# A change to a kernel

A Trainium2 kernel in Tile for eight cores. Each change is traced through the code before it is run; then its result is given, and at the end why.

## The inputs

From the reference program:

~~~python
kernel_name = 'mk_conv_preact_d1_conv_nhwc64_9be2af'
_drawn_inputs = setup_float32
def setup_float32(seed: int = 0):
    np.random.seed(seed)
    _w = jnp.asarray
    def _rec_inputs():
        import jax
        import jax.numpy as jnp
        _gk = jax.random.key(0)
        x = -0.0001246 + 0.9999 * jax.random.normal(jax.random.fold_in(_gk, 1), (8192, 9, 9, 64), jnp.float32)
        return x
    x = _rec_inputs()
    def _L0_conv_setup():
        import jax, jax.numpy as jnp
        import numpy as np
        WS, STRIDE, GRID, HW = (3, 2, 4, 9)
        HEADS, HEAD_DIM, DIM = (4, 16, 64)
        INNER = HEADS * HEAD_DIM
        BATCH = 8192
        _RI = (np.arange(GRID) * STRIDE)[:, None] + np.arange(WS)[None, :]
        _coords = np.array([[x, y] for x in range(WS) for y in range(WS)])
        _REL = _coords[None, :, :] - _coords[:, None, :] + (WS - 1)
        key = jax.random.key(0)
        ks = jax.random.split(key, 6)
        return {'x': jax.random.normal(ks[0], (BATCH, HW, HW, DIM), jnp.float32), 'w_qkv': jax.random.normal(ks[1], (3 * INNER, DIM), jnp.float32) * 0.05, 'pos_embedding': jax.random.normal(ks[2], (2 * WS - 1, 2 * WS - 1), jnp.float32), 'w1': jax.random.normal(ks[3], (DIM // 2, INNER), jnp.float32) * 0.05, 'b1': jnp.zeros((DIM // 2,), jnp.float32), 'ln_g': jnp.ones((DIM // 2,), jnp.float32), 'ln_b': jnp.zeros((DIM // 2,), jnp.float32), 'w2': jax.random.normal(ks[4], (DIM, DIM // 2), jnp.float32) * 0.05, 'b2': jnp.zeros((DIM,), jnp.float32)}
    _L0_conv_all = _L0_conv_setup()
    _L0_conv_in = {k: v for k, v in _L0_conv_all.items() if k in ('w_qkv', 'pos_embedding', 'w1', 'b1', 'ln_g', 'ln_b', 'w2', 'b2', )}
    del _L0_conv_all
    return {
        "x": x,
        "L0_conv_w_qkv": _L0_conv_in["w_qkv"],
        "L0_conv_pos_embedding": _L0_conv_in["pos_embedding"],
        "L0_conv_w1": _L0_conv_in["w1"],
        "L0_conv_b1": _L0_conv_in["b1"],
        "L0_conv_ln_g": _L0_conv_in["ln_g"],
        "L0_conv_ln_b": _L0_conv_in["ln_b"],
        "L0_conv_w2": _L0_conv_in["w2"],
        "L0_conv_b2": _L0_conv_in["b2"],
    }
def setup_float32(seed=0):
    import zlib
    import numpy as np
    out = dict(_drawn_inputs(seed))
    spreads = {'L0_conv_b1': (0.0, 0.1),
     'L0_conv_ln_g': (1.0, 0.2),
     'L0_conv_ln_b': (0.0, 0.442),
     'L0_conv_b2': (0.0, 0.1)}
    factors = {}
    for name, (base, spread) in spreads.items():
        noise = np.random.default_rng([zlib.crc32(name.encode()), seed]).standard_normal(out[name].shape)
        drawn = base * np.exp(spread * noise) if base else spread * noise
        out[name] = jnp.asarray(drawn.astype(out[name].dtype))
    for name, factor in factors.items():
        out[name] = (out[name] * factor).astype(out[name].dtype)
    return out
def setup_inputs():
    return {k: jnp.asarray(v).astype(jnp.bfloat16) for k, v in setup_float32(0).items()}
~~~

## The kernel

This version passes the check below.

~~~python
import numpy as np
import concourse.bass as bass
from concourse import mybir
from concourse.libnrt import PhysicalAddress
from concourse.replica_groups import get_dma_mask_from_physical, logical_to_physical_core_id
BF = mybir.dt.bfloat16
F32 = mybir.dt.float32
ACT = mybir.ActivationFunctionType
ALU = mybir.AluOpType
AX = mybir.AxisListType
NCORE = 8
T = 128
ROOT = (2, 3) + (4,) * 5
PEER = (2, 3) + (4,) * 7
BLK = 32
LOG_MAX = 27.5
SUM_MAX = 2.0 ** 62
def input_shard_spec():
    return {}
def _consts():
    c = {}
    a = np.arange(128)
    for nb in (2, 3, 4):
        c[f"perm{nb}"] = np.eye(128, dtype=np.float32)[:, :32 * nb]
        c[f"perm{nb}"][:32 * nb] = np.eye(32 * nb)[(16 * nb * (a // 16 % 2) + 16 * (a // 32) + a % 16)[:32 * nb]]
    c["ident"] = np.eye(128, dtype=np.float32)
    p = np.arange(128)
    sec, ch = p // 64, p % 64
    same = (ch[:, None] // 2 == ch[None, :] // 2).astype(np.float32)
    c["gsum0"] = same * (sec[:, None] == 0)
    c["gsum1"] = same
    blk = (p[:, None] // 32 == p[None, :] // 32).astype(np.float32)
    c["mean32"] = blk / 32.0
    c["cent32"] = np.eye(128, dtype=np.float32) - blk / 32.0
    z = np.zeros((108, 16, 64), np.float32)
    for m in range(16):
        for h in range(4):
            z[27 * h:27 * h + 27, m, 16 * h + m] = 1.0
    c["zden"] = z.reshape(108, 1024)
    oh = np.zeros((25, 36, 27), np.float32)
    mk = np.zeros((27, 36), np.float32)
    for gx in range(4):
        for r in range(3):
            for s in range(3):
                col = gx * 9 + r * 3 + s
                for rj in range(3):
                    for sj in range(3):
                        j = rj * 9 + 2 * gx + sj
                        oh[(rj - r + 2) * 5 + (sj - s + 2), col, j] = 1.0
                        mk[j, col] = 1.0
    c["oneh"] = oh.reshape(25, 972)
    c["wmask"] = mk
    c["wneg"] = np.tile((mk - 1.0) * np.float32(1e30), (4, 1)).astype(np.float32)
    return c
def _widen(nc, acc, v):
    nc.vector.tensor_tensor(out=acc, in0=v, in1=acc, op=ALU.max)
    nc.vector.scalar_tensor_tensor(out=acc, in0=v, scalar=-1.0, in1=acc, op0=ALU.mult, op1=ALU.max)
class K:
    pass
def _setup(tc, nc, ins, k, pool, spool, pp, dpool):
    cn = _consts()
    scr = k.px.tile([128, 5184], BF, name="scr", tag="x")
    used = [0]
    def scratch(p, n):
        used[0] += n
        return scr[0:p, used[0] - n:used[0]]
    def const(name, temp=False):
        a = cn[name]
        d = nc.inline_tensor(a, name="cst_" + name)
        t = scratch(*a.shape) if temp else pool.tile(list(a.shape), BF, name="c_" + name)[:]
        nc.gpsimd.dma_start(out=t, in_=d[:, :])
        return t
    k.ident = const("ident")
    k.perm = {nb: const(f"perm{nb}") for nb in (2, 3, 4)}
    k.gsum0 = const("gsum0")
    k.gsum1 = const("gsum1")
    k.mean32 = const("mean32")
    cent = const("cent32", True)
    k.zden = const("zden")
    oneh = const("oneh", True)
    wmask = const("wmask", True)
    wq, w1, w2 = ins["L0_conv_w_qkv"], ins["L0_conv_w1"], ins["L0_conv_w2"]
    wqs = pool.tile([64, 3, 64], BF, name="wqs")
    nc.sync.dma_start(out=wqs[:], in_=wq[:, :].rearrange("(t o) c -> o t c", t=3))
    k.wbd = []
    for t in range(3):
        pt = pp.tile([128, 2, 1024], BF, name="ptw", tag="h")
        nc.tensor.transpose(pt[0:64, 0, 0:64], wqs[:, t, :], k.ident[0:64, 0:64])
        nc.tensor.transpose(pt[64:128, 0, 0:64], wqs[:, t, :], k.ident[0:64, 0:64])
        wb = pool.tile([128, 128], BF, name=f"wbd{t}")
        nc.vector.memset(wb[:], 0.0)
        for z in (0, 64):
            dst, src = wb[z:z + 64, z:z + 64], pt[z:z + 64, 0, 0:64]
            if t < 2:
                dst, src = dst.rearrange("p (d h) -> p h d", h=4), src.rearrange("p (h d) -> p h d", h=4)
            nc.vector.tensor_copy(out=dst, in_=src)
        k.wbd.append(wb)
    w1s = pool.tile([32, 64], BF, name="w1s")
    nc.sync.dma_start(out=w1s[:], in_=w1[:, :])
    pw = pp.tile([128, 2, 512], F32, name="pw1", tag="h")
    nc.tensor.matmul(pw[0:64, 0, 0:32], lhsT=w1s[:], rhs=cent[0:32, 0:32], start=True, stop=True)
    w1r = scratch(64, 288).rearrange("p (r o) -> p r o", o=32)
    nc.vector.tensor_copy(out=w1r, in_=pw[0:64, 0:1, 0:32].to_broadcast([64, 9, 32]))
    dr = dpool.tile([576, 32], BF, name="w1rep")
    nc.sync.dma_start(out=dr[:, :].rearrange("(c r) o -> c r o", r=9), in_=w1r)
    gt = scratch(128, 288).rearrange("p (r o) -> p r o", o=32)
    for hf in range(2):
        nc.sync.dma_start(out=gt[64 * hf:64 * hf + 64], in_=dr[:, :].rearrange("(i p) o -> p i o", p=64))
    k.wrot = pool.tile([128, 17, 32], BF, name="wrot")
    nc.vector.memset(k.wrot[:], 0.0)
    for r in range(9):
        nc.sync.dma_start(out=k.wrot[r:128:9, r:r + 9], in_=gt[r:128:9])
    k.zero = pool.tile([128, 128], BF, name="zero")
    nc.vector.memset(k.zero[:], 0.0)
    k.o2 = pool.tile([128, 17, 256], BF, name="o2")
    nc.vector.memset(k.o2[:].rearrange("p a b -> p (a b)").bitcast(mybir.dt.uint32), 0)
    w2s = pool.tile([64, 32], BF, name="w2s")
    nc.sync.dma_start(out=w2s[:], in_=w2[:, :])
    k.w2bd = pool.tile([128, 256], BF, name="w2bd")
    nc.vector.memset(k.w2bd[:], 0.0)
    pt2 = pp.tile([128, 2, 1024], BF, name="ptw2", tag="h")
    for cl in range(4):
        nc.tensor.transpose(pt2[32 * cl:32 * cl + 32, 0, 0:64], w2s[:], k.ident[0:64, 0:64])
    for cl in range(4):
        nc.vector.tensor_copy(out=k.w2bd[32 * cl:32 * cl + 32, 64 * cl:64 * cl + 64], in_=pt2[32 * cl:32 * cl + 32, 0, 0:64])
    vb = pool.tile([128, 3], BF, name="vb")
    for j, nm in enumerate(("L0_conv_b1", "L0_conv_ln_g", "L0_conv_ln_b")):
        for cl in range(4):
            nc.scalar.dma_start(out=vb[32 * cl:32 * cl + 32, j:j + 1], in_=ins[nm][:].unsqueeze(1))
    pb = pp.tile([128, 2, 512], F32, name="pb", tag="h")
    nc.tensor.matmul(pb[:, 0, 0:1], lhsT=cent, rhs=vb[:, 0:1], start=True, stop=True)
    k.vec = pool.tile([128, 4], F32, name="vec")
    nc.vector.tensor_copy(out=k.vec[:, 0:1], in_=pb[:, 0, 0:1])
    nc.vector.tensor_copy(out=k.vec[:, 1:3], in_=vb[:, 1:3])
    nc.vector.memset(k.vec[:, 3:4], 1e-5)
    k.b1c, k.lng, k.lnb, k.eps = (k.vec[:, j:j + 1] for j in range(4))
    k.b2 = pool.tile([128, 64], BF, name="b2")
    nc.sync.dma_start(out=k.b2[:], in_=ins["L0_conv_b2"][:].unsqueeze(0).to_broadcast([128, 64]))
    pos = pool.tile([25, 1], BF, name="pos")
    nc.sync.dma_start(out=pos[:], in_=ins["L0_conv_pos_embedding"][:, :].rearrange("a b -> (a b)").unsqueeze(1))
    pe = pp.tile([128, 2, 512], F32, name="pe", tag="h")
    for col in range(36):
        nc.tensor.matmul(pe[0:27, 0, col:col + 1], lhsT=oneh[:, 27 * col:27 * col + 27],
                         rhs=pos[:], start=True, stop=True)
    k.biasv = pool.tile([27, 36], F32, name="biasv")
    nc.vector.tensor_copy(out=k.biasv[:], in_=pe[0:27, 0, 0:36])
    ef = pool.tile([27, 36], F32, name="ef")
    nc.scalar.activation(out=ef[:], in_=k.biasv[:], func=ACT.Exp)
    k.expb = pool.tile([108, 36], BF, name="expb")
    eb = pool.tile([27, 36], BF, name="eb")
    nc.vector.tensor_tensor(out=eb[:], in0=ef[:], in1=wmask, op=ALU.mult)
    for h in range(4):
        nc.sync.dma_start(out=k.expb[27 * h:27 * h + 27], in_=eb[:])
    k.lmax = pool.tile([128, 144], F32, name="lmax")
    nc.gpsimd.memset(k.lmax[:], 0.0)
    _widen(nc, k.lmax[0:27, 0:36], k.biasv[:])
    k.flags = pool.tile([1, NCORE * 128], F32, name="flags")
    nc.gpsimd.memset(k.flags[:], 0.0)
    k.flag = pool.tile([128, 1], F32, name="flag")
    k.verdict = pool.tile([1, 1], mybir.dt.int32, name="verdict")
    k.kbd = []
    k.vbd = []
    k.xt = []
    for j in range(2):
        if j == 0:
            kb = pool.tile([128, 216 * 32 + 640], BF, name="kbd")
            nc.gpsimd.memset(kb[:].bitcast(mybir.dt.uint32), 0)
            k.kbd += [kb, kb]
        vb_ = pool.tile([108, 2, 2, 4, 2, 64, 4], BF, name=f"vbd{j}")
        nc.vector.memset(vb_[:].rearrange("p a b c d e f -> p (a b c d e f)").bitcast(mybir.dt.uint32), 0)
        k.vbd.append(vb_)
        x_ = pool.tile([128, 64, T], BF, name=f"xt{j}")
        nc.gpsimd.memset(x_[:, 45:64].rearrange("p a b -> p (a b)").bitcast(mybir.dt.uint32), 0)
        k.xt.append(x_)
    nc.scalar.preload_act_table_set("natural_log_exp_and_others")
    k.blkno = 0
class _Tile:
    def __init__(self, tc, nc, k, t, nblk, xsrc):
        self.tc, self.nc, self.k, self.t, self.xsrc = tc, nc, k, t, xsrc
        self.nblk, self.n = nblk, 32 * nblk
        self.xt = k.xt[t % 2][:].rearrange("p a b -> p (a b)")[:, 0:64 * self.n].rearrange("p (q i) -> p q i", i=self.n)
    def load(self):
        self.x = self.k.px.tile([T, 5184], BF, name="x", tag="x")
        self.nc.sync.dma_start(out=self.x[0:self.n], in_=self.xsrc)
    def transpose(self, u):
        nc, k, n = self.nc, self.k, self.n
        c0 = 16 * u
        nq = min(16, 45 - c0)
        xv = self.x[0:n].rearrange("p (a c) -> p a c", c=64)
        pt = k.pg.tile([128, 2048], BF, name="pt", tag="g")
        for j in range(nq):
            for s in range(2):
                nc.tensor.transpose(pt[64 * s:64 * s + 64, j * 128:j * 128 + n], xv[:, c0 + j + 36 * s, :], k.perm[self.nblk][0:n])
        nc.vector.tensor_copy(out=self.xt[:, c0:c0 + nq, :], in_=pt[:, 0:nq * 128].rearrange("p (a b) -> p a b", b=128)[:, :, 0:n])
    def _stat(self, ps, q, src):
        self.nc.tensor.matmul(ps[:, 0:self.n], lhsT=(self.k.gsum0 if q < 9 else self.k.gsum1), rhs=src, start=(q == 0), stop=(q == 44))
    def mean(self, u):
        nc, k, n = self.nc, self.k, self.n
        if u == 0:
            self.ps = k.pg.tile([128, 1024], F32, name="pstat", tag="g")
        for q in range(8 * u, min(45, 8 * u + 8)):
            self._stat(self.ps, q, self.xt[:, q, :])
        if u == 5:
            self.m = k.psm.tile([128, T], BF, name="m")
            nc.scalar.activation(out=self.m[:, 0:n], in_=self.ps[:, 0:n], func=ACT.Copy, scale=1.0 / 162.0)
    def centre(self, u):
        nc, k, n = self.nc, self.k, self.n
        c0 = 9 * u
        xs = self.xt[:, c0:c0 + 9]
        nc.vector.tensor_tensor(out=xs, in0=xs, in1=self.m[:, None, 0:n].to_broadcast([128, 9, n]), op=ALU.subtract)
        if u < 4:
            dst = self.x[:, 1152 * u:1152 * u + 1152].rearrange("p (q i) -> p q i", i=T)[:, :, 0:n]
        else:
            self.sq = k.psq.tile([128, 9, T], BF, name="sq")
            dst = self.sq[:, :, 0:n]
        nc.gpsimd.tensor_tensor(out=dst, in0=xs, in1=xs, op=ALU.mult)
    def var(self, u):
        nc, k, n = self.nc, self.k, self.n
        if u == 0:
            self.ps = k.pg.tile([128, 1024], F32, name="pstat2", tag="g")
        for q in range(9 * u, 9 * u + 9):
            self._stat(self.ps, q, self.x[:, 128 * q:128 * q + n] if q < 36 else self.sq[:, q - 36, 0:n])
        if u == 4:
            lv = k.psm.tile([128, T], F32, name="lv")
            nc.scalar.activation(out=lv[:, 0:n], in_=self.ps[:, 0:n], func=ACT.Ln, scale=1.0 / 162.0, bias=k.eps)
            self.rs = k.psm.tile([128, T], BF, name="rs")
            nc.scalar.activation(out=self.rs[:, 0:n], in_=lv[:, 0:n], func=ACT.Exp, scale=-0.5)
    def norm(self, u):
        xs = self.xt[:, 9 * u:9 * u + 9]
        self.nc.vector.tensor_tensor(out=xs, in0=xs, in1=self.rs[:, None, 0:self.n].to_broadcast([128, 9, self.n]), op=ALU.mult)
    def reload(self):
        self.r = self.k.px.tile([T, 5184], BF, name="xr", tag="x")
        self.nc.sync.dma_start(out=self.r[0:self.n], in_=self.xsrc)
    def bias2(self, u):
        n = self.n
        xv = self.r[0:n].rearrange("p (a c) -> p a c", c=64)[:, 27 * u:27 * u + 27]
        self.nc.gpsimd.tensor_tensor(out=xv, in0=xv, in1=self.k.b2[0:n, None, :].to_broadcast([n, 27, 64]), op=ALU.add)
    def gelu(self, lo=0, hi=None):
        nc, k = self.nc, self.k
        hi = hi or self.n
        gf = self.g[:, lo:hi].rearrange("p a b -> p (a b)")
        nc.scalar.activation(out=gf, in_=gf, func=ACT.Gelu, scale=k.lng, bias=k.lnb)
        nc.scalar.preload_act_table_set("natural_log_exp_and_others")
    def out(self, u, lo=0, hi=None):
        nc, k = self.nc, self.k
        hi = hi or self.n
        xv = self.r[lo:hi].rearrange("p (y x c) -> p y x c", x=9, c=64)
        pt = k.pg.tile([128, 1024], F32, name="pw2", tag="g")
        pt = pt[lo:hi]
        if u < 5:
            for ex in range(4):
                nc.tensor.matmul(pt[:, 256 * ex:256 * ex + 256], lhsT=self.g[:, lo:hi, 5 * u + ex], rhs=k.w2bd[:], start=True, stop=True)
            ny = 2 if u < 4 else 1
            dst = xv[:, 2 * u:2 * u + ny, 0:8].rearrange("p y (a b) c -> p y a (b c)", b=2)
            src = pt.rearrange("p (a y f) -> p y a f", a=4, y=2)[:, 0:ny]
            nc.vector.tensor_tensor(out=dst, in0=src, in1=dst, op=ALU.add)
        else:
            w2 = k.w2bd[:].rearrange("p (y x c) -> p y x c", y=2, x=2)[:, :, 0, :]
            for ey in range(4):
                nc.tensor.matmul(pt[:, 128 * ey:128 * ey + 128].rearrange("p (a b) -> p a b", b=64),
                                 lhsT=self.g[:, lo:hi, 5 * ey + 4], rhs=w2, start=True, stop=True)
            nc.tensor.matmul(pt[:, 512:576], lhsT=self.g[:, lo:hi, 24], rhs=w2[:, 0], start=True, stop=True)
            dst = xv[:, :, 8, :]
            nc.vector.tensor_tensor(out=dst, in0=pt[:, 0:576].rearrange("p (a b) -> p a b", b=64), in1=dst, op=ALU.add)
SG = (3, 3, 3, 3, 2, 2)
class _Block:
    def __init__(self, nc, k, tl, B, b):
        self.nc, self.k, self.tl, self.b = nc, k, tl, b
        self.kbd, self.vbd = k.kbd[B % 2], k.vbd[B % 2]
    def qk(self, u):
        nc, k = self.nc, self.k
        if u == 0:
            self.q = k.pq.tile([128, 45, 32], BF, name="q")
            self.kk = k.pk.tile([128, 45, 32], BF, name="k")
        xb = self.tl.xt[:, 0:45].rearrange("p q (m b n) -> p q m b n", m=2, n=16)[:, :, :, self.b]
        pt = k.pg.tile([128, 2, 512], F32, name="pqk", tag="g")
        jobs = (((0, 0), (0, 15)), ((1, 0), (1, 15)), ((1, 30), (0, 30)))[u]
        for bank, (which, c0) in enumerate(jobs):
            nc.tensor.matmul(pt[:, bank, 0:480].rearrange("p (q m n) -> p q m n", m=2, n=16), lhsT=k.wbd[which][:],
                             rhs=xb[:, c0:c0 + 15], start=True, stop=True)
        qd, kd = (z[:].rearrange("p (a q) i -> p a (q i)", a=3) for z in (self.q, self.kk))
        if u == 0:
            nc.scalar.activation(out=qd[:, 0:2], in_=pt[:, :, 0:480], func=ACT.Copy)
        elif u == 1:
            nc.vector.tensor_copy(out=kd[:, 0:2], in_=pt[:, :, 0:480])
        else:
            nc.vector.tensor_copy(out=kd[:, 2], in_=pt[:, 0, 0:480])
            nc.scalar.activation(out=qd[:, 2], in_=pt[:, 1, 0:480], func=ACT.Copy)
    def kdiag(self):
        kd = self.kbd[:, 0:216 * 32].rearrange("p (g h f) -> p g h f", g=2, h=4)
        kf = self.kk[:].rearrange("p q i -> p (q i)")
        for h in range(4):
            src = kf[h:128:4, 0:864]
            src = bass.AP(tensor=src.tensor, offset=src.offset, ap=[list(src.ap[0]), [576, 2], [1, 864]])
            self.nc.sync.dma_start(out=kd[h:128:4, :, h], in_=src)
    def v(self, u, dve):
        nc, k = self.nc, self.k
        if u == 0:
            self.vs = k.pv.tile([90, 4, 2, 64, 4], BF, name="vs")
        M = 128 if self.tl.nblk == 4 else 90
        xp = self.tl.xt[:, 0:M // 2].rearrange("p q (m i) -> p (q m) i", m=2)
        pt = k.pg.tile([128, 1024], F32, name="pv", tag="g")
        pv = pt[:].rearrange("p (a s c f) -> p a s c f", a=2, s=2, c=4)
        for j in range(8):
            nc.tensor.matmul(pv[0:M, j // 4, :, j % 4], lhsT=xp[:, :, 16 * self.b + 8 * u + j], rhs=k.wbd[2][:], start=True, stop=True)
        dst, src = self.vs[:, 2 * u:2 * u + 2].rearrange("p a s f c -> p (a s) c f"), pv[0:90].rearrange("p a s c f -> p (a s) c f")
        if dve:
            nc.vector.tensor_copy(out=dst, in_=src)
        else:
            nc.scalar.activation(out=dst, in_=src, func=ACT.Copy)
    def vdiag(self):
        for gyy in range(2):
            for h in range(4):
                for im in range(2):
                    s0 = 36 * gyy + im
                    self.nc.sync.dma_start(
                        out=self.vbd[27 * h:27 * h + 27, im, gyy].rearrange("p a s f c -> p (a s) (f c)")[:, :, 64 * h:64 * h + 64],
                        in_=self.vs[s0:s0 + 53:2].rearrange("p a s f c -> p (a s) (f c)")[:, :, 64 * h:64 * h + 64])
    def _scores(self, u):
        nc, k = self.nc, self.k
        if u == 0:
            self.p = k.pp_.tile([108, 16, 2, 144], BF, name="p")
        n0, nn = sum(SG[:u]), SG[u]
        qv = self.q[:].rearrange("p (y x) i -> p y x i", x=9)
        sp = k.pg.tile([128, 2, 512], F32, name="s", tag="g")
        for n in range(nn):
            for im in range(2):
                for gyy in range(2):
                    for s in range(2):
                        img = 16 * im + n0 + n
                        co = ((n * 2 + im) * 2 + gyy) * 36
                        base = qv[64 * s:64 * s + 64, 2 * gyy:2 * gyy + 3, :, img]
                        ap = [list(z) for z in base.ap]
                        rows, cols = ap[1], ap[2]
                        mvap = bass.AP(tensor=base.tensor, offset=base.offset,
                                       ap=[ap[0], [cols[0] * 2, 4], [rows[0], 3], [cols[0], 3]])
                        k0 = gyy * 108 * 32 + img
                        nc.tensor.matmul(sp[:, s, co:co + 36], lhsT=self.kbd[64 * s:64 * s + 64, k0:k0 + 127 * 32 + 1:32],
                                         rhs=mvap, start=True, stop=True)
        return sp, self.p[:, n0:n0 + nn].rearrange("p n m (s f) -> p s (n m) f", s=2), nn
    def score(self, u):
        sp, pv, nn = self._scores(u)
        self.nc.scalar.activation(out=pv, in_=sp[0:108, :, 0:nn * 144].rearrange("p s (a f) -> p s a f", f=72), func=ACT.Exp, scale=0.25)
    def score_shifted(self, u, pool, biasm):
        nc, k = self.nc, self.k
        sp, pv, nn = self._scores(u)
        w = nn * 36
        ts = pool.tile([108, 8 * w], F32, name="ts", tag="ts")
        nc.vector.tensor_scalar(out=ts[:].rearrange("p (s f) -> p s f", s=2), in0=sp[0:108, :, 0:nn * 144], scalar1=0.25, scalar2=None, op0=ALU.mult)
        tv = ts[:].rearrange("p (a f) -> p a f", f=36)
        nc.vector.tensor_tensor(out=tv, in0=tv, in1=biasm[:, None, :].to_broadcast([108, 8 * nn, 36]), op=ALU.add)
        tb = pool.tile([108, 8 * w], BF, name="tb", tag="tb")
        nc.vector.tensor_copy(out=tb[:], in_=ts[:])
        p1 = k.pg.tile([128, 2048], BF, name="p1", tag="g")
        for c in range(8):
            nc.tensor.transpose(p1[0:w, 128 * c:128 * c + 108], tb[:, w * c:w * c + w], k.ident[0:108, 0:108])
        rows = p1[0:w, 0:1024].rearrange("p (c z) -> p c z", c=8)[:, :, 0:108].rearrange("p c (h j) -> p c h j", h=4)
        mx = pool.tile([108, 8, 4], F32, name="mx", tag="mx")
        nc.vector.tensor_reduce(out=mx[0:w], in_=rows, axis=AX.X, op=ALU.max)
        me = pool.tile([108, 8, 4, 27], BF, name="me", tag="me")
        nc.vector.tensor_copy(out=me[0:w], in_=mx[0:w].unsqueeze(3).to_broadcast([w, 8, 4, 27]))
        p2 = k.pg.tile([128, 2048], BF, name="p2", tag="g")
        for c in range(8):
            nc.tensor.transpose(p2[0:108, 128 * c:128 * c + w], me[0:w, c].rearrange("p h j -> p (h j)"), k.ident[0:w, 0:w])
        t8 = ts[:].rearrange("p (c f) -> p c f", c=8)
        nc.vector.tensor_tensor(out=t8, in0=t8, in1=p2[0:108, 0:1024].rearrange("p (c z) -> p c z", c=8)[:, :, 0:w], op=ALU.subtract)
        nc.scalar.activation(out=pv, in_=ts[:].rearrange("p (s a f) -> p s a f", s=2, f=72), func=ACT.Exp)
    def weigh(self, u):
        nc, k = self.nc, self.k
        n0, nn = sum(SG[:u]), SG[u]
        fl = self.p[:, n0:n0 + nn].rearrange("p n m (u f) -> p (n m u) f", f=36)
        nc.vector.tensor_tensor(out=fl, in0=fl, in1=k.expb[:, None, :].to_broadcast([108, nn * 8, 36]), op=ALU.mult)
    def den(self):
        nc, k = self.nc, self.k
        pd = k.pg.tile([128, 1024], F32, name="pden", tag="g")
        for n in range(16):
            for im in range(2):
                nc.tensor.matmul(pd[64 * im:64 * im + 64, 0:144], lhsT=k.zden[:, 64 * n:64 * n + 64], rhs=self.p[:, n, im, :],
                                 start=(n == 0), stop=(n == 15))
        lden = self.lden = k.psm.tile([128, 144], F32, name="lden")
        nc.vector.tensor_scalar(out=lden[:], in0=pd[:, 0:144], scalar1=SUM_MAX, scalar2=1.0 / SUM_MAX, op0=ALU.min, op1=ALU.max)
        nc.scalar.activation(out=lden[:], in_=lden[:], func=ACT.Ln)
        rec = k.psm.tile([128, 144], BF, name="rec")
        nc.scalar.activation(out=rec[:], in_=lden[:], func=ACT.Exp, scale=-1.0)
        self.sd = k.pd.tile([8, 16 * 144], BF, name="recd")
        nc.scalar.dma_start(out=self.sd[:].rearrange("c (n f) -> (c n) f", f=144), in_=rec[:])
    def watch(self):
        _widen(self.nc, self.k.lmax[:], self.lden[:])
    def spread(self):
        k = self.k
        self.rb = k.prb.tile([128, 16, 144], BF, name="rb")
        self.nc.scalar.dma_start(out=self.rb[:].rearrange("p n f -> p (n f)"), in_=self.sd[:].unsqueeze(1).to_broadcast([8, 16, 2304]))
    def av(self, u):
        nc, k = self.nc, self.k
        if u == 0:
            self.o = k.po.tile([128, 9, 16, 16], BF, name="o")
        n0, nn = 6 * u, (6, 6, 4)[u]
        h = nn // 2
        pn = k.pg.tile([128, 2, 512], F32, name="pn", tag="g")
        for n in range(n0, n0 + nn):
            for gy in range(4):
                for im in range(2):
                    co = (n - n0) % h * 144 + gy * 36
                    nc.tensor.matmul(pn[64 * im:64 * im + 64, (n - n0) // h, co:co + 36],
                                     lhsT=self.vbd[:, im, gy % 2, n // 4, gy // 2, :, n % 4],
                                     rhs=self.p[:, n, im, 36 * gy:36 * gy + 36], start=True, stop=True)
        nc.vector.tensor_tensor(out=self.o[:, :, n0:n0 + nn].rearrange("p i (a n) w -> p a (n w) i", a=2),
                                in0=pn[:, :, 0:144 * h].rearrange("p a (w i) -> p a w i", i=9),
                                in1=self.rb[:, n0:n0 + nn].rearrange("p (a n) (w i) -> p a (n w) i", a=2, i=9), op=ALU.mult)
    def rotate(self):
        k = self.k
        for r in range(9):
            self.nc.gpsimd.dma_start(out=k.o2[r:128:9, r:r + 9], in_=self.o[r:128:9].rearrange("p i n w -> p i (n w)"))
    def fold(self):
        nc, k = self.nc, self.k
        self.hp = k.ph.tile([128, 2, 512], F32, name="hp", tag="h")
        for im in range(2):
            z = slice(64 * im, 64 * im + 64)
            nc.tensor.matmul(self.hp[:, im, 0:400], lhsT=k.zero[z], rhs=k.o2[z].rearrange("p a b -> p (a b)")[:, 0:400],
                             start=True, stop=False, skip_group_check=True)
        todo = [[[] for _ in range(4)] for _ in range(2)]
        for im in range(2):
            for j in range(17):
                r, s = divmod((j - im) % 9, 3)
                cls = 2 * (r % 2) + s % 2
                todo[im][cls].append((j, r // 2, s // 2))
        while any(todo[0]) or any(todo[1]):
            for cls in range(4):
                for im in range(2):
                    if not todo[im][cls]:
                        continue
                    j, dr, ds = todo[im][cls].pop(0)
                    hv = self.hp[32 * cls:32 * cls + 32, im, 0:400].rearrange("p (n y x) -> p n y x", y=5, x=5)
                    nc.tensor.matmul(hv[:, :, dr:dr + 4, ds:ds + 4], lhsT=k.wrot[64 * im:64 * im + 64, j],
                                     rhs=k.o2[64 * im:64 * im + 64, j].rearrange("p (n y x) -> p n y x", y=4, x=4),
                                     start=False, stop=not todo[im][cls], skip_group_check=True)
    def square(self):
        nc, k = self.nc, self.k
        self.hs = k.pln.tile([128, 2, 400], BF, name="hs")
        nc.scalar.activation(out=self.hs[:], in_=self.hp[:, :, 0:400], func=ACT.Square, bias=k.b1c)
        self.hc = k.pln.tile([128, 2, 400], BF, name="hc")
        nc.vector.tensor_scalar(out=self.hc[:], in0=self.hp[:, :, 0:400], scalar1=k.b1c, scalar2=None, op0=ALU.add)
    def norm(self):
        nc, k = self.nc, self.k
        for im in range(2):
            nc.tensor.matmul(self.hp[:, im, 0:400], lhsT=k.mean32, rhs=self.hs[:, im], start=True, stop=True)
        nc.scalar.activation(out=self.hp[:, :, 0:400], in_=self.hp[:, :, 0:400], func=ACT.Ln, bias=k.eps)
        rs = k.pln.tile([128, 2, 400], BF, name="hrs")
        nc.scalar.activation(out=rs[:], in_=self.hp[:, :, 0:400], func=ACT.Exp, scale=-0.5)
        if self.b == 0:
            self.tl.g = k.pgl.tile([128, T, 25], BF, name="g")
        gv = self.tl.g[:, 32 * self.b:32 * self.b + 32].rearrange("p (m n) e -> p m (n e)", m=2)
        nc.gpsimd.tensor_tensor(out=gv, in0=self.hc[:], in1=rs[:], op=ALU.mult)
def _pools(tc, es, k):
    def sb(name, bufs):
        return es.enter_context(tc.sbuf_pool(name=name, bufs=bufs))
    k.pc = sb("pc", 1)
    k.px = sb("px", 3)
    k.pq = sb("pq", 1)
    k.pk = sb("pk", 1)
    k.pv = sb("pv", 1)
    k.pp_ = sb("pp", 2)
    k.prb = sb("prb", 1)
    k.po = sb("po", 2)
    k.pgl = sb("pgl", 2)
    k.pln = sb("pln", 1)
    k.psq = sb("psq", 1)
    k.psm = sb("psm", 2)
    k.ph = es.enter_context(tc.psum_pool(name="ph", bufs=1))
    k.pg = es.enter_context(tc.psum_pool(name="pg", bufs=3))
    k.pd = es.enter_context(tc.tile_pool(name="pd", bufs=2, space=bass.MemoryType.DRAM))
def _shifted_pass(tc, nc, ins, k, x2, outf, n):
    with tc.sbuf_pool(name="pz", bufs=1) as pz:
        wneg = nc.inline_tensor(_consts()["wneg"], name="cst_wneg")
        biasm = pz.tile([108, 36], F32, name="biasm")
        neg = pz.tile([108, 36], F32, name="neg")
        nc.sync.dma_start(out=neg[:], in_=wneg[:, :])
        for h in range(4):
            nc.sync.dma_start(out=biasm[27 * h:27 * h + 27], in_=k.biasv[:])
        nc.vector.tensor_tensor(out=biasm[:], in0=biasm[:], in1=neg[:], op=ALU.add)
        with tc.For_i(0, n, 1) as i:
            tl = _Tile(tc, nc, k, 0, 4, x2[bass.ds(i * T, T), :])
            tl.load()
            for fn, nu in ((tl.transpose, 3), (tl.mean, 6), (tl.centre, 5), (tl.var, 5), (tl.norm, 5)):
                for u in range(nu):
                    fn(u)
            for b in range(4):
                bl = _Block(nc, k, tl, b, b)
                for u in range(3):
                    bl.qk(u)
                bl.kdiag()
                for u in range(2):
                    bl.v(u, False)
                bl.vdiag()
                for u in range(6):
                    bl.score_shifted(u, pz, biasm)
                bl.den()
                bl.spread()
                for u in range(3):
                    bl.av(u)
                bl.rotate()
                bl.fold()
                bl.square()
                bl.norm()
            tl.reload()
            for u in range(3):
                tl.bias2(u)
            tl.gelu()
            for u in range(6):
                tl.out(u)
            nc.sync.dma_start(out=outf[bass.ds(i * T, T), :], in_=tl.r[:])
def main_loop(tc, nc, k, sizes, xsrc, groups, send, collect, flags):
    nt, nb = len(sizes), sum(sizes)
    first = [sum(sizes[:t]) for t in range(nt + 1)]
    tl = [_Tile(tc, nc, k, t, sizes[t], xsrc(32 * first[t], 32 * sizes[t])) for t in range(nt)]
    bl = [_Block(nc, k, tl[t], first[t] + b, b) for t in range(nt) for b in range(sizes[t])]
    plan = {}
    def on(B, when, fn):
        plan.setdefault((B, when), []).append(fn)
    def units(fn, us):
        return [lambda u=u: fn(u) for u in us]
    for t in range(nt):
        F, L = first[t], sizes[t]
        if t + 1 < nt:
            f = tl[t + 1]
            work = ([units(f.transpose, range(3))],
                    [[lambda f=f: [f.mean(u) for u in range(6)]], units(f.centre, range(5))],
                    [[lambda f=f: [f.var(u) for u in range(5)]], units(f.norm, range(5))])
            place = {2: (0, 0, 0), 3: (0, 0, 1), 4: (0, 1, 2)}[L]
            for w, b in zip(work, place):
                for part in w:
                    for fn in part:
                        on(F + b, "extra", fn)
        if t + 2 < nt:
            on(F + L - 1, "extra", tl[t + 2].load)
        z, E = tl[t], F + L
        if t < nt - 2:
            on(E + 1, "extra", z.reload)
            for fn in units(z.bias2, range(3)):
                on(E + 2, "extra", fn)
            on(E + 2, "gelu", z.gelu)
            for u in range(6):
                on(E + 3 + u // 3, "extra", lambda z=z, u=u: z.out(u))
            for g, ranks in enumerate(groups[0] if t else groups[1]):
                on(E + 4 + g, "leave", lambda t=t, ranks=ranks: send(t, tl[t].r, 0, tl[t].n, ranks))
        elif t == nt - 2:
            on(E, "extra", z.reload)
            for fn in units(z.bias2, range(3)):
                on(E + 1, "extra", fn)
            on(E + 1, "gelu", z.gelu)
            for u in range(6):
                on(E + 2, "extra", lambda z=z, u=u: z.out(u))
            for g, ranks in enumerate(groups[1]):
                on(E + 2 + g, "leave", lambda t=t, ranks=ranks: send(t, tl[t].r, 0, T, ranks))
        else:
            on(F + 1, "extra", z.reload)
            for fn in units(z.bias2, range(3)):
                on(F + 2, "extra", fn)
            for g, (lo, hi) in enumerate(((0, 64), (64, 96), (96, 128))):
                on(E - 1 + g, "end", lambda z=z, lo=lo, hi=hi: z.gelu(lo, hi))
                for u in range(6):
                    on(E - 1 + g, "end", lambda z=z, u=u, lo=lo, hi=hi: z.out(u, lo, hi))
                on(E - 1 + g, "leave", lambda t=t, lo=lo, hi=hi: send(t, tl[t].r, lo, hi, sum(groups[0], ())))
    f = tl[0]
    f.load()
    tl[1].load()
    for u in range(3):
        f.transpose(u)
    for u in range(6):
        f.mean(u)
    for u in range(5):
        f.centre(u)
    for u in range(5):
        f.var(u)
    for u in range(5):
        f.norm(u)
    for u in range(3):
        bl[0].qk(u)
    bl[0].kdiag()
    for u in range(2):
        bl[0].v(u, False)
    bl[0].vdiag()
    def at(B):
        return bl[B] if 0 <= B < nb else None
    def step(B):
        cur, prv, old, nxt = at(B), at(B - 1), at(B - 2), at(B + 1)
        collect(B, 0)
        for u in range(3):
            if cur:
                cur.score(2 * u)
                cur.score(2 * u + 1)
            if prv:
                prv.av(u)
            if cur:
                cur.weigh(2 * u)
                cur.weigh(2 * u + 1)
        if nxt:
            for u in range(3):
                nxt.qk(u)
            nxt.kdiag()
        collect(B, 1)
        if old:
            old.fold()
            old.square()
        if prv:
            prv.rotate()
        if cur:
            cur.den()
        extra = plan.get((B, "extra"), [])
        gelu = plan.get((B, "gelu"), [])
        work = []
        if nxt:
            work.append(lambda: nxt.v(0, bool(gelu)))
        work += extra[:1]
        if old:
            work.append(old.norm)
        if cur:
            work += [cur.spread, cur.watch]
        work += gelu
        if nxt:
            work += [lambda: nxt.v(1, bool(gelu)), nxt.vdiag]
        work += extra[1:] + plan.get((B, "end"), []) + plan.get((B, "leave"), [])
        for fn in work:
            fn()
    for B in range(nb + 2):
        step(B)
        if B == nb:
            flags()
def _chip_root(arm):
    rank = arm.logical % NCORE
    phys = logical_to_physical_core_id(arm.logical - rank, arm.node_id_4)
    pa = PhysicalAddress.from_phys(phys, node_id=arm.node_id_4)
    return rank, pa, get_dma_mask_from_physical(arm.pa.phys, phys)
def _mask_of(arm, rank):
    src = logical_to_physical_core_id(arm.logical - arm.logical % NCORE + rank, arm.node_id_4)
    dst = logical_to_physical_core_id(arm.logical - arm.logical % NCORE, arm.node_id_4)
    return get_dma_mask_from_physical(src, dst)
FULL = ((0, 1, 2), (3, 4), (5, 6, 7))
SHORT = ((0, 1, 2, 3, 4), (5, 6, 7))
N0, N1 = 32 * sum(ROOT), 32 * sum(PEER)
def _departures():
    nt, nb = len(PEER), sum(PEER)
    d = []
    for t in range(nt - 1):
        E = sum(PEER[:t + 1])
        groups = FULL if 0 < t < nt - 2 else SHORT
        d += [(E + (4 if t < nt - 2 else 2) + g, t, 0, 32 * PEER[t], r) for g, r in enumerate(groups)]
    d += [(nb - 1 + g, nt - 1, lo, hi, sum(FULL, ())) for g, (lo, hi) in enumerate(((0, 64), (64, 96), (96, 128)))]
    return sorted(d)
def _send(tc, cc, sem, t, r, lo, hi, ranks, recv):
    for arm in tc.SwitchCoreId([mybir.EngineType.Pool]):
        rank, pa, mask = _chip_root(arm)
        if rank and rank in ranks:
            cc.remote_dma(recv[t][rank - 1, lo:hi], r[lo:hi], remote_sem=sem, pid=pa.pnc,
                          routing_id=pa.rid, dma_engine_mask=mask)
def _arrived(tc, cc, sem, dest, ranks):
    for arm in tc.SwitchCoreId([mybir.EngineType.Pool]):
        if arm.logical % NCORE == 0:
            inc = sum(bin(_mask_of(arm, r)).count("1") for r in ranks if r)
            cc.wait_inc(sem, inc, acquire=dest)
class _Gather:
    def __init__(self, tc, nc, cc, sems, recv, outf):
        self.tc, self.nc, self.cc, self.sems, self.recv, self.outf = tc, nc, cc, sems, recv, outf
        self.due, self.pend, self.begun = _departures(), [], False
    def arrive(self, until):
        if self.due and not self.begun and self.due[0][0] <= until:
            self.cc.wait_entry_barrier(synchronizes=[self.recv[0][:]])
            self.begun = True
        while self.due and self.due[0][0] <= until:
            _, t, lo, hi, ranks = self.due.pop(0)
            ranks = [r for r in ranks if r]
            _arrived(self.tc, self.cc, self.sems[(t, lo, ranks[0])], [self.recv[t][r - 1, lo:hi] for r in ranks], ranks)
            self.pend += [(t, r, i, min(hi, i + 64)) for r in ranks for i in range(lo, hi, 64)]
    def store(self, n):
        for t, r, a, b in self.pend[:n]:
            row = N0 + (r - 1) * N1 + 32 * sum(PEER[:t])
            self.nc.sync.dma_start(out=self.outf[row + a:row + b, :], in_=self.recv[t][r - 1, a:b])
        del self.pend[:n]
def _send_flags(tc, cc, sem, k, recvf):
    for arm in tc.SwitchCoreId([mybir.EngineType.Pool]):
        rank, pa, mask = _chip_root(arm)
        if rank:
            cc.remote_dma(recvf[rank - 1], k.flag[:], remote_sem=sem, pid=pa.pnc,
                          routing_id=pa.rid, dma_engine_mask=mask)
def _collect_flags(tc, nc, cc, sem, k, recvf):
    _arrived(tc, cc, sem, [recvf[:]], range(1, NCORE))
    nc.gpsimd.dma_start(out=k.flags[:, 128:], in_=recvf[:].rearrange("r p o -> o (r p)"))
    nc.gpsimd.dma_start(out=k.flags[:, 0:128], in_=k.flag[:])
def _flag(nc, k):
    nc.vector.tensor_reduce(out=k.flag[:], in_=k.lmax[:], axis=AX.X, op=ALU.max)
def _verdict(nc, k):
    nc.vector.tensor_reduce(out=k.flag[0:1], in_=k.flags[:], axis=AX.X, op=ALU.max)
    nc.vector.tensor_scalar(out=k.verdict[:], in0=k.flag[0:1], scalar1=LOG_MAX, scalar2=None, op0=ALU.is_le)
def kernel(tc, ins, outs):
    from contextlib import ExitStack
    nc = tc.nc
    pid = nc.partition_id()
    k = K()
    with ExitStack() as es, nc.allow_low_precision(reason="bf16 storage"):
        _pools(tc, es, k)
        x2 = ins["x"][:, :, :, :].rearrange("b h w c -> b (h w c)")
        outf = outs[0][:, :, :, :].rearrange("b h w c -> b (h w c)")
        pdr = es.enter_context(tc.tile_pool(name="pdr", bufs=1, space=bass.MemoryType.DRAM))
        recv = [pdr.tile([NCORE - 1, 32 * n, 5184], BF, name=f"recv{t}") for t, n in enumerate(PEER)]
        recvf = pdr.tile([NCORE - 1, 128, 1], F32, name="recvf")
        keys = [(t, lo, [r for r in ranks if r][0]) for _, t, lo, hi, ranks in _departures()] + ["flags"]
        cc = es.enter_context(tc.collective(replica_groups=[list(range(NCORE))], shared_outs=[r[:] for r in recv] + [recvf[:]], sems=len(keys)))
        sems = dict(zip(keys, cc.sems))
        _setup(tc, nc, ins, k, k.pc, None, k.ph, k.pd)
        with tc.manual_schedule():
            with tc.If(pid < 1) as cmp:
                ga = _Gather(tc, nc, cc, sems, recv, outf)
                pace = sum(PEER) / sum(ROOT)
                def gather(B, when):
                    if when == 0:
                        ga.arrive(pace * B - 2)
                    ga.store((2, 3)[when])
                def store(t, r, lo, hi, ranks):
                    row = 32 * sum(ROOT[:t])
                    nc.sync.dma_start(out=outf[row + lo:row + hi, :], in_=r[lo:hi])
                own = ((0,),)
                main_loop(tc, nc, k, ROOT, lambda o, n: x2[o:o + n, :], (own, own), store, gather, lambda: _flag(nc, k))
                ga.store(99)
                _collect_flags(tc, nc, cc, sems["flags"], k, recvf)
                _verdict(nc, k)
                ga.arrive(999)
                ga.store(999)
            with cmp.Else():
                peer = nc.s_assert_within(pid, 1, NCORE - 1, skip_runtime_bounds_check_because="core 0 takes the other arm")
                def send(t, r, lo, hi, ranks):
                    _send(tc, cc, sems[(t, lo, [r for r in ranks if r][0])], t, r, lo, hi, ranks, recv)
                def report():
                    _flag(nc, k)
                    nc.vector.memset(k.verdict[:], 1)
                    _send_flags(tc, cc, sems["flags"], k, recvf)
                main_loop(tc, nc, k, PEER, lambda o, n: x2[bass.ds(peer * N1 + (N0 - N1 + o), n), :], (FULL, SHORT), send, lambda B, when: None, report)
            ok = nc.values_load(k.verdict[0:1, 0:1], min_val=0, max_val=1)
            with tc.If(ok < 1):
                _shifted_pass(tc, nc, ins, k, x2, outf, 64)
def bench_kernel(tc, ins, outs):
    from contextlib import ExitStack
    nc = tc.nc
    k = K()
    sizes = (2, 3) + (4,) * NT
    with ExitStack() as es, nc.allow_low_precision(reason="bf16 storage"):
        _pools(tc, es, k)
        _setup(tc, nc, ins, k, k.pc, None, k.ph, k.pd)
        x2 = ins["x"][:, :, :, :].rearrange("b h w c -> b (h w c)")
        outf = outs[0][:, :, :, :].rearrange("b h w c -> b (h w c)")
        def store(t, r, lo, hi, ranks):
            row = 32 * sum(sizes[:t])
            nc.sync.dma_start(out=outf[row + lo:row + hi, :], in_=r[lo:hi])
        with tc.manual_schedule():
            main_loop(tc, nc, k, sizes, lambda o, n: x2[o:o + n, :], (((0,),), ((0,),)), store, lambda B, when: None, lambda: _flag(nc, k))
~~~

## The check

Each version is built for the chip and then run in the instruction-level simulator with its race detector on. The run must end, and the outputs must be finite and agree with the reference within bounds. A version can fail by a data race, a semaphore race, a deadlock, NaN or inf, wrong values, a read of memory that it has not written, or a refusal by the build. The simulator fills memory that was never written with NaN and refuses most reads of bytes that still belong to an earlier tile. Tile gives a tile its slot at its first write; tiles of one tag take their slots in the order in which the code first writes them, while other ready work may be reordered; a deadlock over slots is found when the kernel is built.

## Change 1, to the kernel above

~~~diff
--- before.py
+++ after.py
@@ -241,9 +241,10 @@
         gf = self.g[:, lo:hi].rearrange("p a b -> p (a b)")
         nc.scalar.activation(out=gf, in_=gf, func=ACT.Gelu, scale=k.lng, bias=k.lnb)
         nc.scalar.preload_act_table_set("natural_log_exp_and_others")
-    def out(self, u, lo=0, hi=None):
+    def out(self, u, lo=0, hi=None, pool=False):
         nc, k = self.nc, self.k
         hi = hi or self.n
+        self.lo = lo
         xv = self.r[lo:hi].rearrange("p (y x c) -> p y x c", x=9, c=64)
         pt = k.pg.tile([128, 1024], F32, name="pw2", tag="g")
         pt = pt[lo:hi]
@@ -253,7 +254,7 @@
             ny = 2 if u < 4 else 1
             dst = xv[:, 2 * u:2 * u + ny, 0:8].rearrange("p y (a b) c -> p y a (b c)", b=2)
             src = pt.rearrange("p (a y f) -> p y a f", a=4, y=2)[:, 0:ny]
-            nc.vector.tensor_tensor(out=dst, in0=src, in1=dst, op=ALU.add)
+            self._add(dst, src, pool)
         else:
             w2 = k.w2bd[:].rearrange("p (y x c) -> p y x c", y=2, x=2)[:, :, 0, :]
             for ey in range(4):
@@ -261,7 +262,19 @@
                                  lhsT=self.g[:, lo:hi, 5 * ey + 4], rhs=w2, start=True, stop=True)
             nc.tensor.matmul(pt[:, 512:576], lhsT=self.g[:, lo:hi, 24], rhs=w2[:, 0], start=True, stop=True)
             dst = xv[:, :, 8, :]
-            nc.vector.tensor_tensor(out=dst, in0=pt[:, 0:576].rearrange("p (a b) -> p a b", b=64), in1=dst, op=ALU.add)
+            self._add(dst, pt[:, 0:576].rearrange("p (a b) -> p a b", b=64), pool)
+    def _add(self, dst, src, pool):
+        nc, k = self.nc, self.k
+        if not pool:
+            nc.vector.tensor_tensor(out=dst, in0=src, in1=dst, op=ALU.add)
+            return
+        w = 1
+        for z in src.shape[1:]:
+            w *= z
+        tmp = k.psq.tile([128, 9, T], BF, name="sq")[:].rearrange("p a b -> p (a b)")[self.lo:self.lo + src.shape[0], 0:w]
+        tmp = tmp.rearrange("p (a b c) -> p a b c", b=src.shape[2], c=src.shape[3]) if len(src.shape) == 4 else tmp.rearrange("p (a b) -> p a b", b=src.shape[2])
+        nc.scalar.activation(out=tmp, in_=src, func=ACT.Copy)
+        nc.gpsimd.tensor_tensor(out=dst, in0=tmp, in1=dst, op=ALU.add)
 SG = (3, 3, 3, 3, 2, 2)
 class _Block:
     def __init__(self, nc, k, tl, B, b):
@@ -534,33 +547,34 @@
         if t + 2 < nt:
             on(F + L - 1, "extra", tl[t + 2].load)
         z, E = tl[t], F + L
+        late = 1 if t < nt - 3 else 0
+        if t < nt - 1:
+            R = E - 2 if t == nt - 2 else E - 1 + 2 * late
+            on(R, "extra", z.reload)
+            for fn in units(z.bias2, range(3)):
+                on(R + 1, "extra", fn)
         if t < nt - 2:
-            on(E + 1, "extra", z.reload)
-            for fn in units(z.bias2, range(3)):
-                on(E + 2, "extra", fn)
-            on(E + 2, "gelu", z.gelu)
+            on(E + 1 + late, "gelu", z.gelu)
             for u in range(6):
-                on(E + 3 + u // 3, "extra", lambda z=z, u=u: z.out(u))
-            for g, ranks in enumerate(groups[0] if t else groups[1]):
-                on(E + 4 + g, "leave", lambda t=t, ranks=ranks: send(t, tl[t].r, 0, tl[t].n, ranks))
+                on(E + 2 + late + u // 3, "extra", lambda z=z, u=u: z.out(u))
+            for g, ranks in enumerate(groups[0] if t and t != nt - 4 else groups[1]):
+                on(E + 3 + late + g, "leave", lambda t=t, ranks=ranks: send(t, tl[t].r, 0, tl[t].n, ranks))
         elif t == nt - 2:
-            on(E, "extra", z.reload)
-            for fn in units(z.bias2, range(3)):
-                on(E + 1, "extra", fn)
-            on(E + 1, "gelu", z.gelu)
-            for u in range(6):
-                on(E + 2, "extra", lambda z=z, u=u: z.out(u))
-            for g, ranks in enumerate(groups[1]):
-                on(E + 2 + g, "leave", lambda t=t, ranks=ranks: send(t, tl[t].r, 0, T, ranks))
+            for lo, hi, B in ((0, 64, E - 1), (64, 128, E + 1)):
+                on(B, "gelu", lambda z=z, lo=lo, hi=hi: z.gelu(lo, hi))
+                for u in range(6):
+                    on(B + u // 3, "end", lambda z=z, u=u, lo=lo, hi=hi: z.out(u, lo, hi))
+                on(B + 1, "leave", lambda t=t, lo=lo, hi=hi: send(t, tl[t].r, lo, hi, sum(groups[0], ())))
         else:
             on(F + 1, "extra", z.reload)
             for fn in units(z.bias2, range(3)):
                 on(F + 2, "extra", fn)
-            for g, (lo, hi) in enumerate(((0, 64), (64, 96), (96, 128))):
-                on(E - 1 + g, "end", lambda z=z, lo=lo, hi=hi: z.gelu(lo, hi))
+            on(E - 1, "end", lambda z=z: z.gelu(0, 64))
+            on(E + 1, "end", lambda z=z: z.gelu(64, 128))
+            for B, lo, hi in ((E, 0, 64), (E + 1, 64, 96), (E + 1, 96, 128)):
                 for u in range(6):
-                    on(E - 1 + g, "end", lambda z=z, u=u, lo=lo, hi=hi: z.out(u, lo, hi))
-                on(E - 1 + g, "leave", lambda t=t, lo=lo, hi=hi: send(t, tl[t].r, lo, hi, sum(groups[0], ())))
+                    on(B, "end", lambda z=z, u=u, lo=lo, hi=hi: z.out(u, lo, hi, u % 3 == 2))
+                on(B, "end", lambda t=t, lo=lo, hi=hi: send(t, tl[t].r, lo, hi, sum(groups[0], ())))
     f = tl[0]
     f.load()
     tl[1].load()
@@ -639,13 +653,13 @@
 SHORT = ((0, 1, 2, 3, 4), (5, 6, 7))
 N0, N1 = 32 * sum(ROOT), 32 * sum(PEER)
 def _departures():
-    nt, nb = len(PEER), sum(PEER)
+    nt, nb, every = len(PEER), sum(PEER), sum(FULL, ())
     d = []
-    for t in range(nt - 1):
-        E = sum(PEER[:t + 1])
-        groups = FULL if 0 < t < nt - 2 else SHORT
-        d += [(E + (4 if t < nt - 2 else 2) + g, t, 0, 32 * PEER[t], r) for g, r in enumerate(groups)]
-    d += [(nb - 1 + g, nt - 1, lo, hi, sum(FULL, ())) for g, (lo, hi) in enumerate(((0, 64), (64, 96), (96, 128)))]
+    for t in range(nt - 2):
+        E = sum(PEER[:t + 1]) + (4 if t < nt - 3 else 3)
+        d += [(E + g, t, 0, 32 * PEER[t], r) for g, r in enumerate(FULL if t and t != nt - 4 else SHORT)]
+    d += [(nb - 4, nt - 2, 0, 64, every), (nb - 2, nt - 2, 64, 128, every)]
+    d += [(nb, nt - 1, 0, 64, every), (nb + 1, nt - 1, 64, 96, every), (nb + 1, nt - 1, 96, 128, every)]
     return sorted(d)
 def _send(tc, cc, sem, t, r, lo, hi, ranks, recv):
     for arm in tc.SwitchCoreId([mybir.EngineType.Pool]):
~~~

### Trace

1. The diff, hunk by hunk.
 - `out` gains `pool=False` and sets `self.lo = lo`.
 - Both adds in `out` become `self._add(dst, src, pool)`.
 - The new `_add` keeps the VectorE add. With `pool` it instead takes a `psq` tile named "sq", has ScalarE copy PSUM into it, and has GpSimd add it into `r`.
 - `main_loop` moves reload, bias2, gelu, out and send. These touch px tag "x" (3 slots), pgl "g" (2 slots), and pg.
 - `nt-2` now leaves in halves. The last tile's gelu runs in two pieces and its sends move to "end".
 - `_departures` is rewritten to match, which changes the semaphore keys.

2. Operands of `_add` with `pool`. It is called for u=2 and u=5.
 - For u=2, `src` is `pt.rearrange("p (a y f) -> p y a f", a=4, y=2)`, shape [n,2,4,128], so w=1024. The sq tile holds 9·128=1152. With b=4 and c=128, a becomes 2, and `dst` is [n,2,4,128].
 - For u=5, `src` is [n,9,64], so w=576, and the view has a=9, b=64.
 - Partitions are `self.lo:self.lo+n`, giving 0..63, 64..95 and 96..127, the same as `pt[lo:hi]` and `r[lo:hi]`.
 - Does GpSimd see PSUM? No: its inputs are `tmp` and `dst`, both SBUF. The Trainium skill's PSUM page bars GpSimd there and lets ScalarE read.
 - The Copy function is filler in every activation set by the ScalarE page, so the table left by `preload_act_table_set` serves.

3. Is the "sq" slot free, and does the name take new space? Setup makes `wbd0..2` from one variable `wb` in a one-buffer pool and keeps all three alive. The tag therefore follows the name, and "sq" reuses the existing slot with no growth. Its earlier owner is the last tile's centre(4), read by var(4). On peers that is step 27 (F=25 plus place 2); the new owner comes at step 33. Within step 33, u=5's copy waits for u=2's GpSimd add, whose only unfinished inputs are an earlier copy and earlier `r` writes. No cycle, and every byte read was written by the copy just before.

4. PEER steps: E = 2,5,9,13,17,21,25,29,33, nt=9, nb=33. For t<6, late=1: reload at E-1+2=E+1, gelu E+2, out E+3 and E+4, send from E+4, as before. For t=6, late=0: reload 24, bias2 25, gelu 26, out 27/28, sends 28,29,30. For t=7: reload 27, bias2 28, gelu 28 and 30, out 28/29 and 30/31, sends 29 and 31. For t=8: reload 30, bias2 31, gelu 32 and 34, out and send 33, 34, 34.

5. Does an earlier gelu read g before `norm` writes it? Block B's norm runs at step B+2, placed in `work` before `gelu` and "end".
 - t=6: last block 24, norm at 26, gelu at 26 after it.
 - t=7: images 0..63 are blocks 25 and 26, normed at 27 and 28; gelu at 28. The upper half is blocks 27 and 28, normed by 30; gelu at 30.
 - t=8: blocks 29 and 30 are normed by 32, gelu in 32's "end"; blocks 31 and 32 by 34, gelu first in 34's "end", registered before the outs.
 Each slice is passed through Gelu once. No early read.

6. bias2 against out, both on `r`. For t=7, bias2 is in 28's extras and out in 28's "end", which follows. t=6 has 25 before 27; t=8 has 31 before 33. Reload always comes one step ahead of bias2. Order holds.

7. Do three px slots suffice, in code order?
 - Step 22: r4 (sends 21..23), x7 (loaded 20, var at 23), r5. Three.
 - Step 24: x8 loads, then r6 reloads, x8 being registered first. r4's last send and x7's var fell in 23, so the holders are r5, x8, r6.
 - r5 leaves before r7 at 27: t=5 is nt-4, so it uses SHORT: sends at 25 and 26. Free by 27; FULL would have sent in 27 itself.
 - Step 27: r6, x8 (its var precedes the reload in extras), r7.
 - Step 30: r6, r7, and r8 in x8's old slot.
 Early peers: step 6 holds r0, x3, r1, as before. Every needed release stands earlier in code than the waiting write.

8. ROOT: E = 2,5,9,13,17,21,25, the same tail shifted by 8. Step 16: r3 (stored at 17), x6, r4. Step 19 takes r5 after r3's store. Its single group frees tiles sooner. Closed.

9. pgl, two slots. g7 is first written at 27; g5's last out is at 25. g8 is first written at 31; g6's last out is at 28, and g7 is still held by outs at 31. Two at a time.

10. Semaphore keys. `_departures` gives t=0..4 at E+4+g, t=5 with SHORT, t=6 at E+3+g with FULL, t=7 at 29 and 31, t=8 at 33, 34, 34. `main_loop` uses `groups[0] if t and t != nt - 4`, with nt=9 on peers, the same t=5. Keys are (t, lo, first nonzero rank): (7,0,1), (7,64,1), (8,0,1), (8,64,1), (8,96,1), all unique. Count: 2+12+2+3+2+3=24, plus flags 25, against 26 before. Each semaphore takes one send per named rank and one wait, and `_arrived` sums the masks of exactly those ranks.

11. Can the root hang? `arrive` reaches 1.32·B−2, at most 32.3 at B=26, so entries 33 and 34 fall to `ga.arrive(999)` after the flags. Peers send flags after step 33 without depending on the root beyond the entry barrier, whose first entry is still 6. Every wait has its send.

12. Does a half send race with the other half's out? For t=7, step 29 sends `r[0:64]` after "end" has issued u=3..5 on those partitions; step 30 writes 64..127. In 33 and 34 the send is registered after its own six outs, and Tile orders GpSimd and VectorE writes before the read of the same rows. u=2 covers y 4–5, x 0–7 and u=5 covers x=8, disjoint from the other units. All 128 rows leave once.

13. Values: the pool path adds one bf16 rounding of the w2 product before a bf16 result, for a third of the last tile's units. That is small beside the storage rounding. The shifted pass keeps `pool=False`.

14. Weighing: no fault was found. The riskiest new access is r7's reload at step 27 into the three-slot tag. It is closed: SHORT for nt-4 ends r5's sends at 26, and x8's var precedes the reload in extras. The forecast is that the version passes, with residual doubt over the builder's treatment of the new `psq` tile.

Verdict before the run: it passes the check (chance of passing: 85 in 100).

### Result

The version passed the check.

## Why change 1 passed

A near version read memory that it had not written, or went out of bounds:

~~~text
concourse.bass_interp.WorkerFailure: Worker process crashed during simulation: 2 (exit code 1), 3 (exit code 1), 4 (exit code 1), 5 (exit code 1), 6 (exit code 1), 7 (exit code 1), 8 (exit code 1)
Worker 2 raised RuntimeError: Attempt to read data for sbuf tensor g_31934 (id: 732) accessed memory that's potentially conflicting with
- g_27014 (line 464, id: 630)
~~~

From that version to this one:

~~~diff
--- before.py
+++ after.py
@@ -548,20 +548,21 @@
             on(F + L - 1, "extra", tl[t + 2].load)
         z, E = tl[t], F + L
+        late = 1 if t < nt - 3 else 0
         if t < nt - 1:
-            R = E - 1 if t < nt - 2 else E - 2
+            R = E - 2 if t == nt - 2 else E - 1 + 2 * late
             on(R, "extra", z.reload)
             for fn in units(z.bias2, range(3)):
                 on(R + 1, "extra", fn)
         if t < nt - 2:
-            on(E + 1, "gelu", z.gelu)
+            on(E + 1 + late, "gelu", z.gelu)
             for u in range(6):
-                on(E + 2 + u // 2 * 2 // 3, "extra", lambda z=z, u=u: z.out(u))
-            for g, ranks in enumerate(groups[0] if t else groups[1]):
-                on(E + 3 + g, "leave", lambda t=t, ranks=ranks: send(t, tl[t].r, 0, tl[t].n, ranks))
+                on(E + 2 + late + u // 3, "extra", lambda z=z, u=u: z.out(u))
+            for g, ranks in enumerate(groups[0] if t and t != nt - 4 else groups[1]):
+                on(E + 3 + late + g, "leave", lambda t=t, ranks=ranks: send(t, tl[t].r, 0, tl[t].n, ranks))
         elif t == nt - 2:
             for lo, hi, B in ((0, 64, E - 1), (64, 128, E + 1)):
                 on(B, "gelu", lambda z=z, lo=lo, hi=hi: z.gelu(lo, hi))
                 for u in range(6):
-                    on(B + u // 3, "extra", lambda z=z, u=u, lo=lo, hi=hi: z.out(u, lo, hi))
+                    on(B + u // 3, "end", lambda z=z, u=u, lo=lo, hi=hi: z.out(u, lo, hi))
                 on(B + 1, "leave", lambda t=t, lo=lo, hi=hi: send(t, tl[t].r, lo, hi, sum(groups[0], ())))
         else:
@@ -656,5 +657,6 @@
     d = []
     for t in range(nt - 2):
-        d += [(sum(PEER[:t + 1]) + 3 + g, t, 0, 32 * PEER[t], r) for g, r in enumerate(FULL if t else SHORT)]
+        E = sum(PEER[:t + 1]) + (4 if t < nt - 3 else 3)
+        d += [(E + g, t, 0, 32 * PEER[t], r) for g, r in enumerate(FULL if t and t != nt - 4 else SHORT)]
     d += [(nb - 4, nt - 2, 0, 64, every), (nb - 2, nt - 2, 64, 128, every)]
     d += [(nb, nt - 1, 0, 64, every), (nb + 1, nt - 1, 64, 96, every), (nb + 1, nt - 1, 96, 128, every)]
~~~

The tightest place is the second half of tile `nt - 2`. On a peer, E = 29, so `gelu(64, 128)` falls in step 30. Images 96..127 of `g` come from block 28, whose `norm` also runs in step 30.

`step` issues `work += extra[:1]` before `work.append(old.norm)`; `gelu` comes after, and "end" later still. The near version put `z.out(u, lo, hi)` in "extra". At step 30 the first "extra" is `out(0, 64, 128)`, because the last tile's `reload` is registered later. It therefore read `g[:, 64:128, 0]` before block 28's rows were written, and before Gelu. With two pgl slots those bytes still belonged to tile 5's `g`. That fits the message, a read of one `g` conflicting with an older `g`; the message names no call, but in the printed order no other call on a peer reads a `g` ahead of the `norm` that writes it. Now "end" puts all these outs after `old.norm` and `gelu`.

The first half escaped at step 28, where a tile 6 out came first. By the printed lines the root has the same order at step 22; why only workers 2 to 8 are listed is not shown. The deciding rule, no read of bytes still an earlier tile's, is the simulator's; the order is from the code.

On a chip. No chip run of this version is shown, and a pass in the simulator leaves that open.

The trace in hindsight. The forecast was right. Step 5 decided it: it sets block 28's norm at step 30 and places norm before `gelu` and "end", which is the order that the near version broke. It does not spell out that `extra[:1]` runs ahead of `old.norm`, the trap that "end" avoids, and step 14 ranks the px slot of tile 7's reload as the riskiest access instead. The slot, step and key counts recount correctly: 25 semaphores against 26, and an arrive bound of 32.32. The pass settles the doubt in step 14 over the new `psq` tile for the build and simulator.

To carry over. When a software-pipelined loop moves a consumer to the step in which its producer runs, check its position inside that step, including any list whose first item is issued early, against the last write of every slice it reads.
